# Time attention, band attention and GELU feed-forward, each with layer norm

A Trainium2 kernel in Tile, and a series of changes to it. Each change is traced through the code, then its result is given.

`fold` folds the norm weights into the projections and computes a flag; `tc.If(bounded > 0)` then picks `bounded_path`, whose softmax needs no maximum, or `shifted_path`, which subtracts it. The bounded path runs a list of groups as a software pipeline: all `OverTime` groups first, then runs of eight `OverBands` and eight `FeedForward` groups, and step `n` works on stages of groups from `n + 11` down to `n - 2`. `InOrder` pins the tensor, vector, scalar and gpsimd instructions to program order, and Tile adds the waits between engines. PSUM is held as eight tags `ps0` to `ps7` with one slot each; time steps name their banks through `self.banks` and `Attention.place`, other steps take them from the rotating `next_bank`. Tiles of 32-row blocks are transposed by the vector engine and a trip through DRAM, in `turn` and `fetch`.

## The inputs

The reference program's inputs, by name, type and shape:

~~~text
x: float32 [2, 256, 128, 128]
L0_conv_ln_t_w: float32 [128]
L0_conv_ln_t_b: float32 [128]
L0_conv_t_wi: float32 [384, 128]
L0_conv_t_bi: float32 [384]
L0_conv_t_wo: float32 [128, 128]
L0_conv_t_bo: float32 [128]
L0_conv_ln_f_w: float32 [128]
L0_conv_ln_f_b: float32 [128]
L0_conv_f_wi: float32 [384, 128]
L0_conv_f_bi: float32 [384]
L0_conv_f_wo: float32 [128, 128]
L0_conv_f_bo: float32 [128]
L0_conv_ln_n_w: float32 [128]
L0_conv_ln_n_b: float32 [128]
L0_conv_w1: float32 [512, 128]
L0_conv_b1: float32 [512]
L0_conv_w2: float32 [128, 512]
L0_conv_b2: float32 [128]
~~~

## The kernel

This version passes the check below.

~~~python
import math
from contextlib import ExitStack
from functools import partial
import concourse.bass as bass
import concourse.tile as tile
from concourse import mybir
from concourse.masks import make_identity
from concourse._compat import with_exitstack
F32 = mybir.dt.float32
BF16 = mybir.dt.bfloat16
I32 = mybir.dt.int32
AF = mybir.ActivationFunctionType
ALU = mybir.AluOpType
AX = mybir.AxisListType
PSUM = bass.MemoryType.PSUM
DRAM = bass.MemoryType.DRAM
P = 128
H = 4
D = 32
BAND = 16
EPS = 1e-5
NEG = -1e38
NT = 4
GA = 8
GB = 16
RUN = 32
SAFE = 30.0
LARGE = 1e20
EXP_SET = "natural_log_exp_and_others"
class Consts:
    pass
def load_constants(ctx, tc, x, t_wiT, t_woT, f_wiT, f_woT, w1T, w2T, cols, rows):
    nc = tc.nc
    B, T, FB, C = x.shape
    k = Consts()
    k.NI = w1T.shape[1] // P
    const = ctx.enter_context(tc.tile_pool(name="const", bufs=1))
    k.const = const
    k.cols = const.tile([P, 16], F32, name="cols_sb")
    nc.sync.dma_start(k.cols, cols)
    k.rows = const.tile([P, 3, C], F32, name="rows_sb")
    for i in range(3):
        nc.sync.dma_start(k.rows[:, i, :], rows[i : i + 1, :].partition_broadcast(P).squeeze(1))
    def weight(src, n, name):
        t = const.tile([P, n], F32, name=name)
        nc.scalar.dma_start(t, src)
        return t
    k.wiT = (weight(t_wiT, 3 * C, "t_wiT_sb"), weight(f_wiT, 3 * C, "f_wiT_sb"))
    k.woT = (weight(t_woT, C, "t_woT_sb"), weight(f_woT, C, "f_woT_sb"))
    k.w1T = weight(w1T, k.NI * P, "w1T_sb")
    k.w2T = const.tile([P, k.NI, C], F32, name="w2T_sb")
    nc.scalar.dma_start(k.w2T, w2T.rearrange("(j p) c -> p j c", p=P))
    k.ident = const.tile([P, P], F32, name="ident")
    make_identity(nc, k.ident)
    k.mhalf = const.tile([P, NT], F32, name="mhalf")
    nc.vector.memset(k.mhalf, -0.5)
    dram = ctx.enter_context(tc.tile_pool(name="dram", bufs=1, space=DRAM))
    k.x1 = [dram.tile([T, FB, C], F32, name=f"x1_{b}") for b in range(B)]
    return k
def shifted_path(tc, k, x, out):
    nc = tc.nc
    B, T, FB, C = x.shape
    NI = k.NI
    NC_T = T // P
    scale = 1.0 / math.sqrt(D)
    with ExitStack() as ctx:
        gconst = ctx.enter_context(tc.tile_pool(name="gconst", bufs=1))
        xpool = ctx.enter_context(tc.tile_pool(name="gx", bufs=3))
        work = ctx.enter_context(tc.tile_pool(name="gwork", bufs=3))
        small = ctx.enter_context(tc.tile_pool(name="gsmall", bufs=6))
        ps_s = ctx.enter_context(tc.tile_pool(name="gps_s", bufs=2, space=PSUM))
        ps = ctx.enter_context(tc.tile_pool(name="gps", bufs=4, space=PSUM))
        ident_b = gconst.tile([P, P], BF16, name="ident_b")
        nc.vector.tensor_copy(ident_b, k.ident)
        mask_t = gconst.tile([P, 3, P], BF16, name="mask_t")
        nc.gpsimd.memset(mask_t, 0.0)
        for n in (0, 2):
            nc.gpsimd.affine_select(
                out=mask_t[:, n, :], in_=mask_t[:, n, :], compare_op=ALU.is_ge, fill=NEG, base=0,
                pattern=[[-1, P]], channel_multiplier=1,
            )
        mask_f = gconst.tile([P, NT, P], BF16, name="mask_f")
        nc.gpsimd.memset(mask_f, 0.0)
        for s in (1, -1):
            nc.gpsimd.affine_select(
                out=mask_f, in_=mask_f, compare_op=ALU.is_ge, fill=NEG, base=BAND,
                pattern=[[0, NT], [-s, P]], channel_multiplier=s,
            )
        bqs = []
        for i in (2, 7):
            t = gconst.tile([P, 1], F32, name=f"bqs{i}")
            nc.vector.tensor_scalar_mul(t, k.cols[:, i : i + 1], scale)
            bqs.append(t)
        def col(i):
            return k.cols[:, i : i + 1]
        def norm_transposed(src, w_col, b_col):
            stats = small.tile([P, NT, 6], F32, name="stats")
            mv = small.tile([P, NT, 2], F32, name="mv")
            for i in range(NT):
                nc.vector.bn_stats(stats[:, i, :], src(i))
                nc.vector.bn_aggr(mv[:, i, :], stats[:, i, :])
            rstd = small.tile([P, NT], F32, name="rstd")
            nc.gpsimd.tensor_scalar(rstd, mv[:, :, 1], EPS, None, ALU.add)
            nc.gpsimd.tensor_tensor(rstd, rstd, k.mhalf, ALU.pow)
            xh = work.tile([P, NT, C], F32, name="xh")
            xp = ps.tile([P, NT * P], F32, name="xp", tag="ps")
            for i in range(NT):
                nc.vector.tensor_scalar(
                    xh[:, i, :], src(i), mv[:, i, 0:1], rstd[:, i : i + 1], ALU.subtract, ALU.mult
                )
                nc.tensor.transpose(xp[:, i * P : (i + 1) * P], xh[:, i, :], k.ident)
            xnT = work.tile([P, NT * P], F32, name="xnT")
            nc.scalar.activation(xnT, xp, AF.Identity, bias=col(b_col), scale=col(w_col))
            return xnT
        def attention(src, dst, which, banks, mask, exp_after):
            c0 = 5 * which
            xnT = norm_transposed(src, c0, c0 + 1)
            wi, wo = k.wiT[which], k.woT[which]
            qp = ps.tile([P, NT * P], F32, name="qp", tag="ps")
            nc.tensor.matmul(qp, wi[:, 0:C], xnT, start=True, stop=True)
            qT = work.tile([P, NT * P], F32, name="qT")
            nc.scalar.activation(qT, qp, AF.Identity, bias=bqs[which], scale=scale)
            kp = ps.tile([P, NT * P], F32, name="kp", tag="ps")
            nc.tensor.matmul(kp, wi[:, C : 2 * C], xnT, start=True, stop=True)
            kT = work.tile([P, NT * P], F32, name="kT")
            nc.scalar.activation(kT, kp, AF.Identity, bias=col(c0 + 3), scale=1.0)
            vp = ps.tile([P, NT, C], F32, name="vp", tag="ps")
            for i in range(NT):
                nc.tensor.matmul(
                    vp[:, i], xnT[:, i * P : (i + 1) * P], wi[:, 2 * C : 3 * C], start=True, stop=True
                )
            v = work.tile([P, NT, C], F32, name="v")
            nc.vector.tensor_copy(v, vp)
            pT = {}
            for bi, (rows_, _) in enumerate(banks):
                nb = sum(len(ks) for _, _, ks in rows_)
                nr = len(rows_)
                for hp in range(H // 2):
                    sp = ps_s.tile([P, 2, 512], F32, name="sp")
                    for j in range(2):
                        nc.tensor.matmul(
                            sp[:, j, 0 : nb * P], ident_b, mask.rearrange("p a b -> p (a b)"),
                            start=True, stop=False,
                        )
                    for ri, (qi, n, ks) in enumerate(rows_):
                        for j in range(2):
                            r = slice((2 * hp + j) * D, (2 * hp + j + 1) * D)
                            nc.tensor.matmul(
                                sp[:, j, n * P : (n + len(ks)) * P],
                                qT[r, qi * P : (qi + 1) * P],
                                kT[r, ks[0] * P : (ks[-1] + 1) * P],
                                start=False, stop=(ri == nr - 1),
                            )
                    nmax = small.tile([P, 2, nr], F32, name="nmax")
                    if nr == nb:
                        nc.vector.tensor_reduce(
                            nmax, sp[:, :, 0 : nb * P].rearrange("p j (n k) -> p j n k", k=P),
                            AX.X, ALU.max, negate=True,
                        )
                    else:
                        for ri, (_, n, ks) in enumerate(rows_):
                            nc.vector.tensor_reduce(
                                nmax[:, :, ri : ri + 1], sp[:, :, n * P : (n + len(ks)) * P],
                                AX.X, ALU.max, negate=True,
                            )
                    p = work.tile([P, 2, nb * P], F32, name="p", tag="p")
                    rsum = small.tile([P, 2, nr], F32, name="rsum")
                    for j in range(2):
                        for ri, (_, n, ks) in enumerate(rows_):
                            e = nc.scalar.activation(
                                p[:, j, n * P : (n + len(ks)) * P],
                                sp[:, j, n * P : (n + len(ks)) * P],
                                AF.Exp, bias=nmax[:, j, ri : ri + 1], scale=1.0,
                                accum_out=rsum[:, j, ri : ri + 1],
                            )
                            order_act(e, exp_after)
                            last_exp[0] = e.ins
                    nc.vector.reciprocal(rsum, rsum)
                    if nr == nb:
                        pv = p.rearrange("p j (n k) -> p (j n) k", k=P)
                        nc.gpsimd.tensor_tensor(
                            pv, pv,
                            rsum.rearrange("p j n -> p (j n)").unsqueeze(2).to_broadcast([P, 2 * nb, P]),
                            ALU.mult,
                        )
                    else:
                        for ri, (_, n, ks) in enumerate(rows_):
                            pv = p[:, :, n * P : (n + len(ks)) * P]
                            nc.gpsimd.tensor_tensor(
                                pv, pv, rsum[:, :, ri : ri + 1].to_broadcast([P, 2, len(ks) * P]),
                                ALU.mult,
                            )
                    for j in range(2):
                        tp = ps.tile([P, 512], F32, name="tp", tag="ps")
                        for n in range(nb):
                            nc.tensor.transpose(
                                tp[:, n * P : (n + 1) * P], p[:, j, n * P : (n + 1) * P], k.ident
                            )
                        t = work.tile([P, nb * P], F32, name="pT", tag="pT", bufs=6)
                        if j == 0:
                            nc.vector.tensor_copy(t, tp[:, 0 : nb * P])
                        else:
                            nc.scalar.copy(t, tp[:, 0 : nb * P])
                        pT[bi, 2 * hp + j] = t
            op = ps.tile([P, NT * P], F32, name="op", tag="ps")
            for bi, (_, cols_) in enumerate(banks):
                for c, (ki, n, m, qi) in enumerate(cols_):
                    first = c == 0 or qi >= cols_[c - 1][3] + cols_[c - 1][2]
                    last = c == len(cols_) - 1 or cols_[c + 1][3] >= qi + m
                    for h in range(H):
                        r = slice(h * D, (h + 1) * D)
                        nc.tensor.matmul(
                            op[r, qi * P : (qi + m) * P], v[:, ki, r], pT[bi, h][:, n * P : (n + m) * P],
                            start=first, stop=last,
                        )
            oT = work.tile([P, NT * P], F32, name="oT")
            nc.scalar.activation(oT, op, AF.Identity, bias=col(c0 + 4), scale=1.0)
            yp = ps.tile([P, NT, C], F32, name="yp", tag="ps")
            for i in range(NT):
                nc.tensor.matmul(yp[:, i], oT[:, i * P : (i + 1) * P], wo, start=True, stop=True)
            nc.vector.tensor_tensor(dst, yp, dst, ALU.add)
        last_exp = [None]
        last_gelu = [None]
        def order_act(ins, after):
            if after is not None:
                tc.add_manual_dep(
                    ins.ins, after.name,
                    mybir.DependencyInfo(mybir.DependencyClass.NoSync, mybir.DependencyReason.DATA),
                    reason="activation tables",
                )
        seq_per = NT // NC_T
        banks_t = []
        for s in range(seq_per):
            a = s * NC_T
            banks_t.append(([(a, 0, [a]), (a + 1, 1, [a, a + 1])], [(a, 0, 2, a), (a + 1, 2, 1, a + 1)]))
        for b in range(B):
            xv = x[b].rearrange("(o p) f c -> p o f c", p=P)
            x1v = k.x1[b].rearrange("(o p) f c -> p o f c", p=P)
            for f0 in range(0, FB, GA):
                xt = xpool.tile([P, GA, NC_T, C], F32, name="xt", tag="x")
                for o in range(NC_T):
                    nc.sync.dma_start(xt[:, :, o, :], xv[:, o, f0 : f0 + GA, :])
                for g in range(0, GA, seq_per):
                    cur = xt[:, g : g + seq_per].rearrange("p f o c -> p (f o) c")
                    rd = work.tile([P, NT, C], F32, name="rd")
                    nc.gpsimd.tensor_tensor(
                        rd, cur, k.rows[:, 0:1, :].to_broadcast([P, NT, C]), ALU.add
                    )
                    attention(lambda i: cur[:, i, :], rd, 0, banks_t, mask_t, None)
                    for o in range(NC_T):
                        nc.sync.dma_start(
                            x1v[:, o, f0 + g : f0 + g + seq_per, :],
                            rd.rearrange("p (f o) c -> p f o c", o=NC_T)[:, :, o, :],
                        )
        banks_f = [([(i, i, [i]) for i in range(NT)], [(i, i, 1, i) for i in range(NT)])]
        for b in range(B):
            x1v = k.x1[b].rearrange("t f c -> f t c")
            outv = out[b].rearrange("t f c -> f t c")
            for t0 in range(0, T, GB):
                xt = xpool.tile([P, GB, C], F32, name="xb", tag="x")
                nc.sync.dma_start(xt, x1v[:, t0 : t0 + GB, :])
                x2 = xpool.tile([P, GB, C], F32, name="x2", tag="x2", bufs=2)
                nc.gpsimd.tensor_tensor(
                    x2, xt, k.rows[:, 1:2, :].to_broadcast([P, GB, C]), ALU.add
                )
                after = last_gelu[0]
                for g in range(0, GB, NT):
                    attention(
                        lambda i: xt[:, g + i, :], x2[:, g : g + NT, :], 1, banks_f, mask_f, after
                    )
                after = last_exp[0]
                for g in range(0, GB, NT):
                    cur = x2[:, g : g + NT, :]
                    xnT = norm_transposed(lambda i: cur[:, i, :], 10, 11)
                    hT = work.tile([P, NI, NT * P], F32, name="hT", bufs=2)
                    for j in range(NI):
                        hp_ = ps.tile([P, NT * P], F32, name="hp", tag="ps")
                        nc.tensor.matmul(hp_, k.w1T[:, j * P : (j + 1) * P], xnT, start=True, stop=True)
                        e = nc.scalar.activation(hT[:, j, :], hp_, AF.Gelu, bias=col(12 + j), scale=1.0)
                        order_act(e, after)
                        last_gelu[0] = e.ins
                    res = work.tile([P, NT, C], F32, name="res")
                    nc.gpsimd.tensor_tensor(
                        res, cur, k.rows[:, 2:3, :].to_broadcast([P, NT, C]), ALU.add
                    )
                    zp = ps.tile([P, NT, C], F32, name="zp", tag="ps")
                    for i in range(NT):
                        for j in range(NI):
                            nc.tensor.matmul(
                                zp[:, i], hT[:, j, i * P : (i + 1) * P], k.w2T[:, j, :],
                                start=(j == 0), stop=(j == NI - 1),
                            )
                    nc.vector.tensor_tensor(res, zp, res, ALU.add)
                    nc.sync.dma_start(outv[:, t0 + g : t0 + g + NT, :], res)
def fold(tc, k):
    nc = tc.nc
    const = k.const
    C = P
    scale = 1.0 / math.sqrt(D)
    def col(i):
        return k.cols[:, i : i + 1]
    k.ones = const.tile([P, P], F32, name="ones")
    nc.vector.memset(k.ones, 1.0)
    k.wf, k.wn, k.bq, k.orow = [], [], [], []
    tests = const.tile([P, 6], F32, name="tests")
    with tc.tile_pool(name="foldp", bufs=2) as fp, tc.tile_pool(name="foldps", bufs=1, space=PSUM) as pp:
        for a in range(2):
            c0 = 5 * a
            wi, wo = k.wiT[a], k.woT[a]
            bp = pp.tile([P, 2], F32, name="bp")
            nc.tensor.matmul(bp[:, 0:1], wi[:, 0:C], col(c0 + 1), start=True, stop=True)
            nc.tensor.matmul(bp[:, 1:2], wi[:, 2 * C : 3 * C], col(c0 + 1), start=True, stop=True)
            bq = const.tile([P, 1], F32, name=f"bq{a}")
            nc.vector.tensor_scalar(bq, bp[:, 0:1], col(c0 + 2), scale, ALU.add, ALU.mult)
            bv = fp.tile([P, 1], F32, name="bv")
            nc.vector.tensor_tensor(bv, bp[:, 1:2], col(c0 + 4), ALU.add)
            wf = const.tile([P, 3 * C], F32, name=f"wf{a}")
            nc.vector.tensor_scalar(wf[:, 0:C], wi[:, 0:C], col(c0), scale, ALU.mult, ALU.mult)
            nc.vector.tensor_scalar(wf[:, C : 3 * C], wi[:, C : 3 * C], col(c0), None, ALU.mult)
            wn = const.tile([P, C], F32, name=f"wn{a}")
            nc.vector.tensor_scalar(wn, wo, -1.0, None, ALU.mult)
            bvb = fp.tile([P, P], F32, name="bvb")
            nc.vector.tensor_scalar(bvb, k.ones, bv, None, ALU.mult)
            op = pp.tile([P, C], F32, name="op")
            nc.tensor.matmul(op, bvb, wo, start=True, stop=True)
            orow = const.tile([P, C], F32, name=f"orow{a}")
            nc.vector.tensor_tensor(orow, op, k.rows[:, a, :], ALU.add)
            brp = pp.tile([1, P], F32, name="brp")
            nc.tensor.matmul(brp, bq, k.ident, start=True, stop=True)
            br = fp.tile([1, P], F32, name="br")
            nc.vector.tensor_copy(br, brp)
            gq = pp.tile([P, P], F32, name="gq")
            nc.tensor.matmul(gq, wf[:, 0:C], wf[:, 0:C], start=True, stop=False)
            nc.tensor.matmul(gq, br, br, start=False, stop=True)
            gk = pp.tile([P, P], F32, name="gk")
            nc.tensor.matmul(gk, wf[:, C : 2 * C], wf[:, C : 2 * C], start=True, stop=True)
            gs = fp.tile([P, P], F32, name="gs")
            nc.vector.tensor_copy(gs, gq)
            nc.vector.tensor_tensor(gs, gk, gs, ALU.mult)
            for h in range(H):
                r = slice(h * D, (h + 1) * D)
                nc.vector.tensor_reduce(tests[r, 3 * a : 3 * a + 1], gs[r, r], AX.X, ALU.add)
            for j, w in ((1, wf[:, 2 * C : 3 * C]), (2, wo)):
                sq = fp.tile([P, P], F32, name="sq")
                nc.vector.tensor_tensor(sq, w, w, ALU.mult)
                nc.vector.tensor_reduce(tests[:, 3 * a + j : 3 * a + j + 1], sq, AX.X, ALU.add)
            k.wf.append(wf)
            k.wn.append(wn)
            k.bq.append(bq)
            k.orow.append(orow)
        b1p = pp.tile([P, k.NI], F32, name="b1p")
        for j in range(k.NI):
            nc.tensor.matmul(
                b1p[:, j : j + 1], k.w1T[:, j * P : (j + 1) * P], col(11), start=True, stop=True
            )
        k.b1 = const.tile([P, k.NI], F32, name="b1")
        nc.vector.tensor_tensor(k.b1, b1p, k.cols[:, 12 : 12 + k.NI], ALU.add)
        k.w1f = const.tile([P, k.NI * P], F32, name="w1f")
        nc.vector.tensor_scalar(k.w1f, k.w1T, col(10), None, ALU.mult)
        tp = pp.tile([P, 6], F32, name="tp")
        nc.tensor.matmul(tp, k.ones, tests, start=True, stop=True)
        ok = fp.tile([P, 6], F32, name="ok")
        for a in range(2):
            nc.vector.tensor_scalar(
                ok[:, 3 * a : 3 * a + 1], tp[:, 3 * a : 3 * a + 1], SAFE * SAFE / (C * (C + 1)), None, ALU.is_le
            )
            nc.vector.tensor_scalar(
                ok[:, 3 * a + 1 : 3 * a + 3], tp[:, 3 * a + 1 : 3 * a + 3], LARGE, None, ALU.is_le
            )
        allok = fp.tile([P, 1], F32, name="allok")
        nc.vector.tensor_reduce(allok, ok, AX.X, ALU.min)
        flag = const.tile([P, 1], I32, name="flag")
        nc.vector.tensor_copy(flag, allok)
    return nc.values_load(flag[0:1, 0:1], min_val=0, max_val=1)
def by_rows(t):
    return t.rearrange("p (t i q) -> p i t q", i=NT, q=D)
def by_tile(t):
    return t.rearrange("p (i t q) -> p i t q", i=NT, q=D)
class Group:
    def __init__(self, path, src, dst, before=None, store=None):
        self.path, self.src, self.dst = path, src, dst
        self.before, self.store = before, store
    def load(self):
        if self.before is not None:
            self.before()
    def bias(self):
        pass
    def statistics(self):
        path, vector = self.path, self.path.vector
        self.mv = path.small.tile([P, NT, 2], F32, name="mv", bufs=16)
        stats = path.small.tile([P, NT, 6], F32, name="stats")
        for i in range(NT):
            vector.bn_stats(stats[:, i, :], self.src()[:, i, :])
        for i in range(NT):
            vector.bn_aggr(self.mv[:, i, :], stats[:, i, :])
    def root(self):
        path, gpsimd = self.path, self.path.gpsimd
        self.rstd = path.small.tile([P, NT], F32, name="rstd", bufs=16)
        gpsimd.tensor_scalar(self.rstd, self.mv[:, :, 1], EPS, None, ALU.add)
        gpsimd.tensor_tensor(self.rstd, self.rstd, path.k.mhalf, ALU.pow)
    def root_by_scalar(self):
        path, vector = self.path, self.path.vector
        var = self.mv[:, :, 1]
        ln = path.small.tile([P, NT], F32, name="lnv")
        path.scalar.activation(ln, var, AF.Ln, bias=path.eps)
        y = path.small.tile([P, NT], F32, name="y")
        path.scalar.activation(y, ln, AF.Exp, scale=-0.5)
        t = path.small.tile([P, NT], F32, name="vy")
        vector.scalar_tensor_tensor(t, var, EPS, y, ALU.add, ALU.mult)
        vector.scalar_tensor_tensor(t, t, -0.5, y, ALU.mult, ALU.mult)
        self.rstd = path.small.tile([P, NT], F32, name="rstd", bufs=16)
        vector.scalar_tensor_tensor(self.rstd, t, 1.5, y, ALU.add, ALU.mult)
    def normalize(self):
        path, vector = self.path, self.path.vector
        self.xh = path.work.tile([P, NT, P], F32, name="xh", bufs=2)
        for i in range(NT):
            vector.tensor_scalar(
                self.xh[:, i, :], self.src()[:, i, :], self.mv[:, i, 0:1], self.rstd[:, i : i + 1],
                ALU.subtract, ALU.mult,
            )
    def turn(self):
        path = self.path
        z = path.work.tile([P, H, P], F32, name="z", bufs=2)
        path.vector.transpose(
            z.rearrange("p c (t q) -> p c t q", q=D), self.xh.rearrange("p t (c q) -> p c t q", q=D)
        )
        self.turned = path.dram.tile([H, D, NT, P], F32, name="turned")
        for i in range(NT):
            path.nc.sync.dma_start(self.turned[:, :, i, :].rearrange("c a x -> a c x"), z[rows_of(i)])
    def fetch(self):
        path = self.path
        self.xnT = path.work.tile([P, NT * P], F32, name="xnT")
        path.nc.sync.dma_start(self.xnT, self.turned.rearrange("c a i x -> (c a) (i x)"))
    def first_half(self):
        pass
    def first_function(self):
        pass
    def first_mask(self):
        pass
    def second_half(self):
        pass
    def second_function(self):
        pass
    def second_mask(self):
        pass
    def queries_keys(self):
        pass
    def take_query(self):
        pass
    def take_key(self):
        pass
    def values(self):
        pass
    def take_values(self):
        pass
    def weigh(self):
        pass
    def invert(self):
        pass
    def divide(self):
        pass
    def output(self):
        pass
    def finish(self):
        pass
class Attention(Group):
    which = None
    place = {}
    def bias(self):
        self.path.gpsimd.tensor_tensor(
            self.dst(), self.src(), self.path.k.orow[self.which].unsqueeze(1).to_broadcast([P, NT, P]), ALU.add
        )
    def queries_keys(self):
        path = self.path
        wf = path.k.wf[self.which]
        self.qp = path.bank([P, NT * P], "qp", self.place.get("qp"))
        product(path, self.qp, wf[:, 0:P], self.xnT)
        self.kp = path.bank([P, NT * P], "kp", self.place.get("kp"))
        product(path, self.kp, wf[:, P : 2 * P], self.xnT)
    def take_query(self):
        path = self.path
        self.qT = path.work.tile([P, NT * P], F32, name="qT")
        path.scalar.activation(self.qT, self.qp, AF.Identity, bias=path.k.bq[self.which], scale=1.0)
    def take_key(self):
        path = self.path
        self.kT = path.work.tile([P, NT * P], F32, name="kT")
        path.scalar.copy(self.kT, self.kp)
    def values(self):
        path = self.path
        wv = path.k.wf[self.which][:, 2 * P : 3 * P]
        self.vp = path.bank([P, NT, P], "vp", self.place.get("vp"))
        for i in range(NT):
            product(path, self.vp[:, i], self.xnT[:, i * P : (i + 1) * P], wv)
    def take_values(self):
        path = self.path
        self.v = path.work.tile([P, NT, P], F32, name="v", bufs=4)
        path.scalar.copy(self.v, self.vp)
    def invert(self):
        path = self.path
        ln = path.work.tile([P, NT * P], F32, name="ln", bufs=2)
        path.scalar.activation(ln, self.rp, AF.Ln)
        self.r0 = path.work.tile([P, NT * P], F32, name="r0", bufs=2)
        path.scalar.activation(self.r0, ln, AF.Exp, scale=-1.0)
    def invert_exactly(self):
        self.r0 = None
        self.r = self.path.work.tile([P, NT * P], F32, name="ln", bufs=2)
        self.path.vector.reciprocal(self.r, self.rp)
    def divide(self):
        path, vector = self.path, self.path.vector
        if self.r0 is None:
            self.oT = path.work.tile([P, NT * P], F32, name="oT", bufs=2)
            u = path.work.tile([P, NT * P], F32, name="u", bufs=2)
            vector.tensor_tensor(by_rows(u), by_tile(self.op), by_tile(self.r), ALU.mult)
            vector.tensor_scalar(self.oT, u, -1.0, None, ALU.mult)
            return
        t = path.work.tile([P, NT * P], F32, name="t", bufs=2)
        vector.tensor_tensor(by_rows(t), by_tile(self.rp), by_tile(self.r0), ALU.mult)
        u = path.work.tile([P, NT * P], F32, name="u", bufs=2)
        vector.tensor_tensor(by_rows(u), by_tile(self.op), by_tile(self.r0), ALU.mult)
        self.oT = path.work.tile([P, NT * P], F32, name="oT", bufs=2)
        vector.scalar_tensor_tensor(self.oT, t, 2.0, u, ALU.subtract, ALU.mult)
    def output(self):
        path = self.path
        self.yp = path.bank([P, NT, P], "yp", self.place.get("yp"))
        for i in range(NT):
            product(path, self.yp[:, i], self.oT[:, i * P : (i + 1) * P], path.k.wn[self.which])
    def finish(self):
        self.path.vector.tensor_tensor(self.dst(), self.yp, self.dst(), ALU.add)
        if self.store is not None:
            self.store()
def rows_of(h):
    return slice(h * D, (h + 1) * D)
def product(path, out, weights, x):
    if not path.by_columns:
        path.tensor.matmul(out, weights, x, start=True, stop=True)
        return
    for c in range(P // D):
        path.tensor.matmul(out[rows_of(c)], weights[:, rows_of(c)], x, start=True, stop=True)
class OverTime(Attention):
    which = 0
    early, late = (1, 2), (0, 3)
    def first_tiles(self):
        path = self.path
        self.p0 = path.work.tile([P, 2, H, 2 * P], F32, name="p0", tag="p", bufs=3)
        self.s0 = {h: path.bank([P, 2, 2 * P], "sp", path.banks[f"a{h}"]) for h in range(H)}
    def second_tiles(self):
        path = self.path
        self.p1 = path.work.tile([P, 2, H, 2, P], F32, name="p1", tag="h", bufs=2)
        self.s1 = {h: path.bank([P, 2, P], "sp", path.banks[f"b{h}"]) for h in range(H)}
    def first_scores(self, h, s):
        r, a = rows_of(h), 2 * s * P
        self.path.tensor.matmul(
            self.s0[h][:, s], self.kT[r, a : a + P], self.qT[r, a : a + 2 * P], start=True, stop=True
        )
    def second_scores(self, h, s):
        r, a = rows_of(h), (2 * s + 1) * P
        self.path.tensor.matmul(
            self.s1[h][:, s], self.kT[r, a : a + P], self.qT[r, a : a + P], start=True, stop=True
        )
    def first_weights(self, heads):
        for h in heads:
            self.path.scalar.activation(self.p0[:, :, h], self.s0[h], AF.Exp)
    def second_weights(self, heads):
        for h in heads:
            self.path.scalar.activation(self.p1[:, :, h, 0], self.s1[h], AF.Exp)
    def mask(self, blk):
        path = self.path
        path.gpsimd.affine_select(
            out=blk, in_=blk, compare_op=ALU.is_ge, fill=path.zero, base=0,
            pattern=[[0, 2], [0, H], [1, P]], channel_multiplier=-1,
        )
    def mask_first(self):
        self.mask(self.p0[:, :, :, 0:P])
    def mask_second(self):
        self.mask(self.p1[:, :, :, 0])
    def add(self, s):
        self.path.gpsimd.tensor_tensor(self.p1[:, s, :, 1], self.p1[:, s, :, 0], self.p0[:, s, :, P : 2 * P], ALU.add)
    def weigh(self):
        path, v = self.path, self.v
        rp = path.bank([P, 2, 2, P], "rp", self.place.get("rp"))
        for n in range(2):
            for h in range(H):
                w = self.p1[:, :, h, 1] if n else self.p0[:, :, h, 0:P]
                path.tensor.matmul(rp[rows_of(h), :, n], path.k.ones[:, 0:D], w, start=True, stop=True)
        op = path.bank([P, 2, 2 * P], "op", self.place.get("op"))
        for s in range(2):
            for h in range(H):
                r = rows_of(h)
                path.tensor.matmul(op[r, s, :], v[:, 2 * s, r], self.p0[:, s, h], start=True, stop=False)
            for h in range(H):
                r = rows_of(h)
                path.tensor.matmul(
                    op[r, s, P : 2 * P], v[:, 2 * s + 1, r], self.p1[:, s, h, 0], start=False, stop=True
                )
        self.op = op.rearrange("p s q -> p (s q)")
        self.rp = rp.rearrange("p s n q -> p (s n q)")
def time_scores(old, new):
    if new is not None:
        new.first_tiles()
    if old is not None:
        old.second_tiles()
    for h, second, s in (
        (0, 1, 0), (1, 0, 0), (2, 0, 0), (3, 1, 0), (0, 1, 1), (3, 1, 1), (0, 0, 0), (3, 0, 0),
        (1, 0, 1), (2, 0, 1), (0, 0, 1), (3, 0, 1), (1, 1, 0), (2, 1, 0), (1, 1, 1), (2, 1, 1),
    ):
        if second and old is not None:
            old.second_scores(h, s)
        if not second and new is not None:
            new.first_scores(h, s)
class OverBands(Attention):
    which = 1
    by_vector = 1
    def scores(self, heads):
        path = self.path
        self.sp = {h: path.bank([P, NT * P], "sp") for h in heads}
        for i in range(NT):
            c = slice(i * P, (i + 1) * P)
            for h in heads:
                r = rows_of(h)
                path.tensor.matmul(self.sp[h][:, c], self.kT[r, c], self.qT[r, c], start=True, stop=True)
    def first_function(self):
        for h in range(H):
            self.path.scalar.activation(self.p[:, h].rearrange("p i q -> p (i q)"), self.sp[h], AF.Exp)
    def first_mask(self):
        path = self.path
        for h in range(H - self.by_vector):
            blk = self.p[:, h]
            for s in (1, -1):
                path.gpsimd.affine_select(
                    out=blk, in_=blk, compare_op=ALU.is_ge, fill=path.zero, base=BAND,
                    pattern=[[0, NT], [-s, P]], channel_multiplier=s,
                )
    def second_mask(self):
        path = self.path
        for h in range(H - self.by_vector, H):
            blk = self.p[:, h]
            path.vector.tensor_tensor(blk, blk, path.band.unsqueeze(1).to_broadcast([P, NT, P]), ALU.mult)
    def first_half(self):
        self.p = self.path.work.tile([P, H, NT, P], F32, name="pf", tag="p", bufs=3)
        self.scores(range(H))
    def weigh(self):
        path = self.path
        self.rp = path.bank([P, NT * P], "rp")
        for h in range(H):
            path.tensor.matmul(
                self.rp[rows_of(h), :], path.k.ones[:, 0:D], self.p[:, h].rearrange("p i q -> p (i q)"),
                start=True, stop=True,
            )
        self.op = path.bank([P, NT * P], "op")
        for i in range(NT):
            c = slice(i * P, (i + 1) * P)
            for h in range(H):
                r = rows_of(h)
                path.tensor.matmul(self.op[r, c], self.v[:, i, r], self.p[:, h, i, :], start=True, stop=True)
class FeedForward(Group):
    def bias(self):
        path = self.path
        path.gpsimd.tensor_tensor(
            self.dst(), self.src(), path.k.rows[:, 2:3, :].to_broadcast([P, NT, P]), ALU.add
        )
    def hidden(self, js):
        path = self.path
        for j in js:
            self.hp[j] = path.bank([P, NT * P], "hp")
            path.tensor.matmul(self.hp[j], path.k.w1f[:, j * P : (j + 1) * P], self.xnT, start=True, stop=True)
    def gelus(self, js):
        path = self.path
        for j in js:
            path.scalar.activation(
                by_rows(self.hT[:, j, :]), by_tile(self.hp[j]), AF.Gelu,
                bias=path.k.b1[:, j : j + 1], scale=1.0,
            )
    def first_half(self):
        self.hp = {}
        self.hT = self.path.work.tile([P, self.path.k.NI, NT * P], F32, name="hT", tag="h", bufs=2)
        self.hidden((0, 1))
    def first_function(self):
        self.gelus((0, 1))
    def second_half(self):
        self.hidden((2, 3))
    def second_function(self):
        self.gelus((2, 3))
    def weigh(self):
        path, NI = self.path, self.path.k.NI
        self.zp = path.bank([P, NT, P], "zp")
        for i in range(NT):
            for j in range(NI):
                path.tensor.matmul(
                    self.zp[:, i], self.hT[:, j, i * P : (i + 1) * P], path.k.w2T[:, j, :],
                    start=(j == 0), stop=(j == NI - 1),
                )
    def divide(self):
        self.path.vector.tensor_tensor(self.dst(), self.zp, self.dst(), ALU.add)
        self.store()
class InOrder:
    def __init__(self, tc, engine):
        self.tc, self.engine = tc, engine
    def __getattr__(self, name):
        emit = getattr(self.engine, name)
        def pinned(*args, **kwargs):
            return self.tc.keep_in_program_order(emit(*args, **kwargs))
        return pinned
class BoundedPath:
    def __init__(self, ctx, tc, k):
        self.tc, self.nc, self.k = tc, tc.nc, k
        self.xpool = ctx.enter_context(tc.tile_pool(name="xpool", bufs=3))
        self.work = ctx.enter_context(tc.tile_pool(name="work", bufs=3))
        self.small = ctx.enter_context(tc.tile_pool(name="small", bufs=6))
        self.ps = ctx.enter_context(tc.tile_pool(name="ps", bufs=1, space=PSUM))
        self.next_bank = 0
        self.banks = dict(zip(("a1", "a2", "b0", "b3", "a0", "a3", "b1", "b2"), range(8)))
        self.tensor, self.vector = InOrder(tc, tc.nc.tensor), InOrder(tc, tc.nc.vector)
        self.scalar, self.gpsimd = InOrder(tc, tc.nc.scalar), InOrder(tc, tc.nc.gpsimd)
        self.dram = ctx.enter_context(tc.tile_pool(name="turns", bufs=3, space=DRAM))
        self.zero = 0.0
        once = ctx.enter_context(tc.tile_pool(name="once", bufs=1))
        self.eps = once.tile([P, 1], F32, name="eps")
        tc.nc.vector.memset(self.eps, EPS)
        self.band = once.tile([P, P], F32, name="band")
        tc.nc.gpsimd.memset(self.band, 1.0)
        for s in (1, -1):
            tc.nc.gpsimd.affine_select(
                out=self.band, in_=self.band, compare_op=ALU.is_ge, fill=0.0, base=BAND,
                pattern=[[-s, P]], channel_multiplier=s,
            )
    def bank(self, shape, name, i=None):
        if i is None:
            i, self.next_bank = self.next_bank, (self.next_bank + 1) % 8
        return self.ps.tile(shape, F32, name=name, tag=f"ps{i}")
    @staticmethod
    def of_times(ap, i, f):
        o = ap.shape[0] // P
        return ap.rearrange("(o t q) f c -> o q t f c", o=o, q=D)[i % o][:, :, f]
    @staticmethod
    def of_bands(ap, a, n):
        return ap[a : a + n].rearrange("t (m q) c -> q (t m) c", q=D)
    def quad(self, held, name, bufs):
        held[name] = self.xpool.tile([P, NT, NT, P], F32, name=name, tag=name, bufs=bufs)
    def groups(self, x, out):
        nc, k = self.nc, self.k
        B, T, FB, C = x.shape
        NC_T = T // P
        for b in range(B):
            for f0 in range(0, FB, GA):
                held = {}
                def load(g, f0=f0, b=b, held=held):
                    if g == 0:
                        self.quad(held, "x", 4)
                    for i in range(2 * g, min(2 * g + 2, NT)):
                        f = f0 + i // NC_T * NT
                        nc.sync.dma_start(held["x"][rows_of(i)], self.of_times(x[b], i, slice(f, f + NT)))
                def store(g, f0=f0, b=b, held=held):
                    for i in range(NT if g % 2 else 0):
                        f = f0 + i // NC_T * NT + g
                        nc.sync.dma_start(
                            self.of_times(k.x1[b], i, slice(f - 1, f + 1)), held["res"][rows_of(i), :, g - 1 : g + 1]
                        )
                def part(name, g, held=held):
                    if name == "res" and name not in held:
                        self.quad(held, "res", 2)
                    return held[name][:, :, g]
                for g in range(NT):
                    yield OverTime(self, partial(part, "x", g), partial(part, "res", g), partial(load, g), partial(store, g))
        for b in range(B):
            for r0 in range(0, T, RUN):
                run = []
                for t0 in range(r0, r0 + RUN, GB):
                    held = {}
                    def load(g, t0=t0, b=b, held=held):
                        if g == 0:
                            self.quad(held, "x", 4)
                            self.quad(held, "x2", 2 * RUN // GB)
                        for i in range(2 * g, min(2 * g + 2, NT)):
                            nc.sync.dma_start(
                                held["x"][rows_of(i)].rearrange("q g t c -> q (g t) c"),
                                self.of_bands(k.x1[b], t0 + NT * i, NT),
                            )
                    def store(g, t0=t0, b=b, held=held):
                        for i in range(NT if g % 2 else 0):
                            nc.sync.dma_start(
                                self.of_bands(out[b], t0 + NT * i + g - 1, 2),
                                held["res"][rows_of(i), g - 1 : g + 1].rearrange("q g t c -> q (g t) c"),
                            )
                    def part(name, g, held=held):
                        if name == "res" and name not in held:
                            self.quad(held, "res", 2)
                        return held[name][:, g]
                    run += [(g, part, load, store) for g in range(NT)]
                for g, part, load, _ in run:
                    yield OverBands(self, partial(part, "x", g), partial(part, "x2", g), partial(load, g))
                for g, part, _, store in run:
                    yield FeedForward(self, partial(part, "x2", g), partial(part, "res", g), None, partial(store, g))
    def run(self, x, out):
        groups = list(self.groups(x, out))
        def do(n, *names):
            if 0 <= n < len(groups):
                for name in names:
                    getattr(groups[n], name)()
        def at(n, kind):
            return 0 <= n < len(groups) and isinstance(groups[n], kind)
        def do_at(n, kind, *names):
            if at(n, kind):
                do(n, *names)
        A = RUN // NT
        self.scalar.preload_act_table_set(EXP_SET)
        for n in range(-11, len(groups) + 2):
            feeds = [at(n - 2 + i, FeedForward) for i in range(5)]
            bands = [at(n - 2 + i, OverBands) for i in range(5)]
            turn = feeds[2] and bands[1]
            old, new = (groups[i] if at(i, OverTime) else None for i in (n, n + 1))
            self.by_columns = at(n - 1, Attention)
            do(n + 11, "load")
            if bands[2] and feeds[1]:
                self.scalar.preload_act_table_set(EXP_SET)
            do_at(n + 4, FeedForward, "root")
            do(n, "first_half", "first_function", "first_mask")
            if old is not None or new is not None:
                time_scores(old, new)
                b = self.banks
                Attention.place = dict(rp=b["b0"], op=b["b3"], yp=b["a1"], qp=b["a2"], kp=b["b1"], vp=b["b2"])
            else:
                Attention.place = {}
            if old is not None:
                old.second_weights(old.late)
            if new is not None:
                new.first_weights(new.early)
            if old is not None:
                old.second_weights(old.early)
                old.mask_second()
                old.add(0)
            if turn:
                do(n, "second_half", "second_function")
            do_at(n + 3, OverTime, "fetch")
            do_at(n + 2, OverBands, "fetch")
            do_at(n + 1, FeedForward, "fetch")
            do_at(n + 2, FeedForward, "normalize", "turn")
            do_at(n + 3, OverBands, "normalize", "turn")
            do_at(n + 4, OverTime, "normalize", "turn")
            do_at(n + 5, OverTime, "statistics")
            if bands[2]:
                do(n, "second_mask")
            do(n - 1, "weigh")
            do(n - 1, "invert_exactly" if turn else "invert")
            if new is not None:
                new.first_weights(new.late)
                new.mask_first()
            if old is not None:
                old.add(1)
            if bands[2] or turn or old is not None:
                do(n - 2, "output", "finish")
            do(n - 1, "divide")
            do_at(n + 5, FeedForward, "statistics")
            if not turn:
                do(n, "second_half", "second_function")
            if not bands[2]:
                do(n, "second_mask", "bias")
                do_at(n + A, OverBands, "bias")
                if at(n - 1, FeedForward) and at(n - 2, OverBands):
                    do_at(n + A - 1, OverBands, "statistics", "root")
                if not turn:
                    do_at(n + A, OverBands, "statistics")
                    if not at(n, OverTime):
                        do_at(n + A, OverBands, "root")
            do_at(n + 2, OverTime, "queries_keys", "take_query", "take_key")
            do_at(n + 1, OverBands, "queries_keys", "take_query", "take_key")
            do_at(n + 5, OverTime, "root_by_scalar")
            if at(n - 1, OverTime):
                do_at(n + A - 1, OverBands, "root_by_scalar")
            if not bands[2] and not turn and old is None:
                do(n - 2, "output", "finish")
            do_at(n + 2, OverTime, "values", "take_values")
            do_at(n + 1, OverBands, "values", "take_values")
            if old is not None or new is not None:
                b = self.banks
                self.banks = dict(
                    a1=b["a1"], a2=b["a2"], b0=b["a0"], b3=b["a3"], a0=b["b0"], a3=b["b1"], b1=b["b3"], b2=b["b2"]
                )
def bounded_path(tc, k, x, out):
    with ExitStack() as ctx:
        BoundedPath(ctx, tc, k).run(x, out)
@with_exitstack
def conv_seq_kernel(
    ctx: ExitStack,
    tc: tile.TileContext,
    x: bass.AP,
    t_wiT: bass.AP,
    t_woT: bass.AP,
    f_wiT: bass.AP,
    f_woT: bass.AP,
    w1T: bass.AP,
    w2T: bass.AP,
    cols: bass.AP,
    rows: bass.AP,
    out: bass.AP,
):
    k = load_constants(ctx, tc, x, t_wiT, t_woT, f_wiT, f_woT, w1T, w2T, cols, rows)
    bounded = fold(tc, k)
    with tc.If(bounded > 0) as cmp:
        bounded_path(tc, k, x, out)
    with cmp.Else():
        shifted_path(tc, k, x, out)
def kernel(**inputs):
    import numpy as np
    import concourse.bacc as bacc
    from concourse.bass_utils import run_bass_kernel_spmd
    a = {k.removeprefix("L0_conv_"): np.asarray(v) for k, v in inputs.items()}
    C = a["x"].shape[-1]
    columns = []
    for k in ("t", "f"):
        columns += [a[f"ln_{k}_w"], a[f"ln_{k}_b"], *a[f"{k}_bi"].reshape(3, C)]
    columns += [a["ln_n_w"], a["ln_n_b"], *a["b1"].reshape(-1, C)]
    arrays = {
        "x": a["x"],
        "t_wiT": a["t_wi"].T,
        "t_woT": a["t_wo"].T,
        "f_wiT": a["f_wi"].T,
        "f_woT": a["f_wo"].T,
        "w1T": a["w1"].T,
        "w2T": a["w2"].T,
        "cols": np.stack(columns, axis=1),
        "rows": np.stack([a["t_bo"], a["f_bo"], a["b2"]]),
    }
    arrays = {f"in_{k}": np.ascontiguousarray(v) for k, v in arrays.items()}
    nc = bacc.Bacc("TRN2", target_bir_lowering=False, num_devices=1)
    args = [
        nc.dram_tensor(k, v.shape, mybir.dt.from_np(v.dtype), kind="ExternalInput").ap()
        for k, v in arrays.items()
    ]
    args.append(nc.dram_tensor("out", a["x"].shape, F32, kind="ExternalOutput").ap())
    with tile.TileContext(nc, schedule_with_timeline_sim=True) as tc:
        conv_seq_kernel(tc, *args)
    r = run_bass_kernel_spmd(nc, [arrays], core_ids=[0])
    return r.results[0]["out"]
~~~

## The check

Each version is built for the chip and then run in the instruction-level simulator with its race detector on. The run must end, and the outputs must be finite and agree with the reference within bounds. A version can fail by a data race (a PSUM bank conflict among them), a semaphore race, a deadlock, NaN or inf, wrong values, a read of memory that it has not written, or a refusal by the build. The simulator fills memory that was never written with NaN and refuses most reads of bytes that still belong to an earlier tile. Tile gives a tile its slot at its first write; tiles of one tag take their slots in the order in which the code first writes them, while other ready work may be reordered; a deadlock over slots is found when the kernel is built.

## Change 1, to the kernel above

~~~diff
--- before.py
+++ after.py
@@ -398,18 +398,6 @@
         self.rstd = path.small.tile([P, NT], F32, name="rstd", bufs=16)
         gpsimd.tensor_scalar(self.rstd, self.mv[:, :, 1], EPS, None, ALU.add)
         gpsimd.tensor_tensor(self.rstd, self.rstd, path.k.mhalf, ALU.pow)
-    def root_by_scalar(self):
-        path, vector = self.path, self.path.vector
-        var = self.mv[:, :, 1]
-        ln = path.small.tile([P, NT], F32, name="lnv")
-        path.scalar.activation(ln, var, AF.Ln, bias=path.eps)
-        y = path.small.tile([P, NT], F32, name="y")
-        path.scalar.activation(y, ln, AF.Exp, scale=-0.5)
-        t = path.small.tile([P, NT], F32, name="vy")
-        vector.scalar_tensor_tensor(t, var, EPS, y, ALU.add, ALU.mult)
-        vector.scalar_tensor_tensor(t, t, -0.5, y, ALU.mult, ALU.mult)
-        self.rstd = path.small.tile([P, NT], F32, name="rstd", bufs=16)
-        vector.scalar_tensor_tensor(self.rstd, t, 1.5, y, ALU.add, ALU.mult)
     def normalize(self):
         path, vector = self.path, self.path.vector
         self.xh = path.work.tile([P, NT, P], F32, name="xh", bufs=2)
@@ -442,6 +430,8 @@
     def second_function(self):
         pass
     def second_mask(self):
+        pass
+    def last_sum(self):
         pass
     def queries_keys(self):
         pass
@@ -539,6 +529,18 @@
 class OverTime(Attention):
     which = 0
     early, late = (1, 2), (0, 3)
+    def root(self):
+        path, vector = self.path, self.path.vector
+        var = self.mv[:, :, 1]
+        ln = path.small.tile([P, NT], F32, name="lnv")
+        path.scalar.activation(ln, var, AF.Ln, bias=path.eps)
+        y = path.small.tile([P, NT], F32, name="y")
+        path.scalar.activation(y, ln, AF.Exp, scale=-0.5)
+        t = path.small.tile([P, NT], F32, name="vy")
+        vector.scalar_tensor_tensor(t, var, EPS, y, ALU.add, ALU.mult)
+        vector.scalar_tensor_tensor(t, t, -0.5, y, ALU.mult, ALU.mult)
+        self.rstd = path.small.tile([P, NT], F32, name="rstd", bufs=16)
+        vector.scalar_tensor_tensor(self.rstd, t, 1.5, y, ALU.add, ALU.mult)
     def first_tiles(self):
         path = self.path
         self.p0 = path.work.tile([P, 2, H, 2 * P], F32, name="p0", tag="p", bufs=3)
@@ -560,8 +562,8 @@
     def first_weights(self, heads):
         for h in heads:
             self.path.scalar.activation(self.p0[:, :, h], self.s0[h], AF.Exp)
-    def second_weights(self, heads):
-        for h in heads:
+    def second_weights(self):
+        for h in self.late + self.early:
             self.path.scalar.activation(self.p1[:, :, h, 0], self.s1[h], AF.Exp)
     def mask(self, blk):
         path = self.path
@@ -573,16 +575,16 @@
         self.mask(self.p0[:, :, :, 0:P])
     def mask_second(self):
         self.mask(self.p1[:, :, :, 0])
-    def add(self, s):
-        self.path.gpsimd.tensor_tensor(self.p1[:, s, :, 1], self.p1[:, s, :, 0], self.p0[:, s, :, P : 2 * P], ALU.add)
+    def add(self, engine, s):
+        engine.tensor_tensor(self.p1[:, s, :, 1], self.p1[:, s, :, 0], self.p0[:, s, :, P : 2 * P], ALU.add)
     def weigh(self):
         path, v = self.path, self.v
-        rp = path.bank([P, 2, 2, P], "rp", self.place.get("rp"))
+        rp = path.bank([P, 2, 2, P], "rp", path.banks["a1"])
         for n in range(2):
             for h in range(H):
                 w = self.p1[:, :, h, 1] if n else self.p0[:, :, h, 0:P]
                 path.tensor.matmul(rp[rows_of(h), :, n], path.k.ones[:, 0:D], w, start=True, stop=True)
-        op = path.bank([P, 2, 2 * P], "op", self.place.get("op"))
+        op = path.bank([P, 2, 2 * P], "op", path.banks["a2"])
         for s in range(2):
             for h in range(H):
                 r = rows_of(h)
@@ -813,21 +815,19 @@
             if bands[2] and feeds[1]:
                 self.scalar.preload_act_table_set(EXP_SET)
             do_at(n + 4, FeedForward, "root")
+            do_at(n + 4, OverTime, "root")
             do(n, "first_half", "first_function", "first_mask")
             if old is not None or new is not None:
                 time_scores(old, new)
                 b = self.banks
-                Attention.place = dict(rp=b["b0"], op=b["b3"], yp=b["a1"], qp=b["a2"], kp=b["b1"], vp=b["b2"])
+                Attention.place = dict(yp=b["b0"], qp=b["b3"], kp=b["b1"], vp=b["b2"])
             else:
                 Attention.place = {}
-            if old is not None:
-                old.second_weights(old.late)
             if new is not None:
                 new.first_weights(new.early)
             if old is not None:
-                old.second_weights(old.early)
+                old.second_weights()
                 old.mask_second()
-                old.add(0)
             if turn:
                 do(n, "second_half", "second_function")
             do_at(n + 3, OverTime, "fetch")
@@ -845,7 +845,8 @@
                 new.first_weights(new.late)
                 new.mask_first()
             if old is not None:
-                old.add(1)
+                old.add(self.gpsimd, 0)
+                old.add(self.vector, 1)
             if bands[2] or turn or old is not None:
                 do(n - 2, "output", "finish")
             do(n - 1, "divide")
@@ -858,14 +859,9 @@
                 if at(n - 1, FeedForward) and at(n - 2, OverBands):
                     do_at(n + A - 1, OverBands, "statistics", "root")
                 if not turn:
-                    do_at(n + A, OverBands, "statistics")
-                    if not at(n, OverTime):
-                        do_at(n + A, OverBands, "root")
+                    do_at(n + A, OverBands, "statistics", "root")
             do_at(n + 2, OverTime, "queries_keys", "take_query", "take_key")
             do_at(n + 1, OverBands, "queries_keys", "take_query", "take_key")
-            do_at(n + 5, OverTime, "root_by_scalar")
-            if at(n - 1, OverTime):
-                do_at(n + A - 1, OverBands, "root_by_scalar")
             if not bands[2] and not turn and old is None:
                 do(n - 2, "output", "finish")
             do_at(n + 2, OverTime, "values", "take_values")
@@ -873,7 +869,7 @@
             if old is not None or new is not None:
                 b = self.banks
                 self.banks = dict(
-                    a1=b["a1"], a2=b["a2"], b0=b["a0"], b3=b["a3"], a0=b["b0"], a3=b["b1"], b1=b["b3"], b2=b["b2"]
+                    a0=b["a1"], b1=b["a2"], a1=b["b0"], a2=b["b3"], a3=b["b1"], b2=b["b2"], b0=b["a0"], b3=b["a3"]
                 )
 def bounded_path(tc, k, x, out):
     with ExitStack() as ctx:
~~~

The change makes the scalar-engine root `OverTime.root`, drops `root_by_scalar`, splits `add` between gpsimd and vector, fixes `rp` and `op` to banks `a1` and `a2`, and alters the bank rotation. Two things are to be checked: whether every bank's earlier tile can be released before its next tile's write is waited on, also where `OverBands` begins, and whether every group has `mv` and `rstd` before `normalize`.

Tags `ps0` to `ps7` have one slot each, and `InOrder` fixes each engine's order. In a time step `first_weights(new.early)` reads `a1` and `a2` before `weigh` writes `rp` and `op` there; `second_weights()` reads the `b` banks before `yp`, `qp`, `kp` and `vp` take them. `first_weights(new.late)` reads `a0` and `a3`, and `divide`, `finish` and the three takes read the other tiles within the step, so the rotation passes on eight distinct, released banks.

Let L be the last `OverTime` group. Step L+1 writes `yp` before `divide` frees `rp` and `op`, so their banks must differ. Step -2 draws banks 0 to 2 from `next_bank`, `sp` now draws 3 to 6, and `yp` draws 7. Bank 7 is `b2`, kept by `b2=b["b2"]`, so `a1` and `a2` never name it. Where `rp` or `op` reuses a bank of `sp`, `first_function` has read it before `weigh`. From step L+2 on, `sp`, `rp`, `op` and `yp` are seven consecutive draws, as in the kernel above.

Group m of `OverTime` has `statistics` in step m-5, and `root` ahead of `normalize` in m-4. `OverBands` has both in m-8, or in m-7 for a group skipped at `turn`, and normalizes in m-3. `FeedForward` uses m-5, m-4 and m-2.

Verdict: it passes the check.

Result: the version passed the check.

## Change 2, to the kernel above

~~~diff
--- before.py
+++ after.py
@@ -473,9 +473,9 @@
     def queries_keys(self):
         path = self.path
         wf = path.k.wf[self.which]
-        self.qp = path.bank([P, NT * P], "qp", self.place.get("qp"))
+        self.qp = path.bank([P, NT * P], "qp")
         product(path, self.qp, wf[:, 0:P], self.xnT)
-        self.kp = path.bank([P, NT * P], "kp", self.place.get("kp"))
+        self.kp = path.bank([P, NT * P], "kp")
         product(path, self.kp, wf[:, P : 2 * P], self.xnT)
     def take_query(self):
         path = self.path
@@ -488,7 +488,7 @@
     def values(self):
         path = self.path
         wv = path.k.wf[self.which][:, 2 * P : 3 * P]
-        self.vp = path.bank([P, NT, P], "vp", self.place.get("vp"))
+        self.vp = path.bank([P, NT, P], "vp")
         for i in range(NT):
             product(path, self.vp[:, i], self.xnT[:, i * P : (i + 1) * P], wv)
     def take_values(self):
@@ -573,8 +573,8 @@
         self.mask(self.p0[:, :, :, 0:P])
     def mask_second(self):
         self.mask(self.p1[:, :, :, 0])
-    def add(self, s):
-        self.path.gpsimd.tensor_tensor(self.p1[:, s, :, 1], self.p1[:, s, :, 0], self.p0[:, s, :, P : 2 * P], ALU.add)
+    def add(self, engine, s):
+        engine.tensor_tensor(self.p1[:, s, :, 1], self.p1[:, s, :, 0], self.p0[:, s, :, P : 2 * P], ALU.add)
     def weigh(self):
         path, v = self.path, self.v
         rp = path.bank([P, 2, 2, P], "rp", self.place.get("rp"))
@@ -827,7 +827,6 @@
             if old is not None:
                 old.second_weights(old.early)
                 old.mask_second()
-                old.add(0)
             if turn:
                 do(n, "second_half", "second_function")
             do_at(n + 3, OverTime, "fetch")
@@ -845,10 +844,14 @@
                 new.first_weights(new.late)
                 new.mask_first()
             if old is not None:
-                old.add(1)
+                old.add(self.gpsimd, 0)
+                old.add(self.vector, 1)
             if bands[2] or turn or old is not None:
                 do(n - 2, "output", "finish")
             do(n - 1, "divide")
+            do_at(n + 5, OverTime, "root_by_scalar")
+            if at(n - 1, OverTime):
+                do_at(n + A - 1, OverBands, "root_by_scalar")
             do_at(n + 5, FeedForward, "statistics")
             if not turn:
                 do(n, "second_half", "second_function")
@@ -863,9 +866,6 @@
                         do_at(n + A, OverBands, "root")
             do_at(n + 2, OverTime, "queries_keys", "take_query", "take_key")
             do_at(n + 1, OverBands, "queries_keys", "take_query", "take_key")
-            do_at(n + 5, OverTime, "root_by_scalar")
-            if at(n - 1, OverTime):
-                do_at(n + A - 1, OverBands, "root_by_scalar")
             if not bands[2] and not turn and old is None:
                 do(n - 2, "output", "finish")
             do_at(n + 2, OverTime, "values", "take_values")
~~~

The change gives `qp`, `kp` and `vp` rotating banks instead of those in `place`, splits `add` between gpsimd and vector after `mask_first`, and moves `root_by_scalar` behind `divide`. Two things are to be checked: whether the rotating banks' previous tiles are all read by work issued ahead of `queries_keys` and `values`, and whether `mv` is complete for each group when `root_by_scalar` reads it.

In a time step `queries_keys` and `values` stand behind both `first_weights` calls, both `second_weights` calls, `finish` of n-2 and `divide` of n-1. Those are the last readers of `s0`, `s1`, `yp`, `rp` and `op`, so whichever three consecutive banks the counter gives, their earlier tiles are read by work ahead in program order. `take_query`, `take_key` and `take_values` read the new tiles before the next `time_scores`.

After the last `OverTime` group L, step L+1 writes `yp` before `divide` frees `rp` and `op`. There `place` is empty, and four `sp`, `rp`, `op` and `yp` draw seven consecutive banks, all different. Later draws are consecutive too, so the counter's starting value only renames banks.

`do_at(n + 5, OverTime, "statistics")` stands before `weigh`, and `root_by_scalar` for that group follows `divide` in the same step. An `OverBands` group m of the first run has `statistics` in step m-8 and `root_by_scalar` in m-7; its `normalize` is in m-3. Each `mv` is therefore complete when read.

Verdict: it passes the check.

Result: the version passed the check.

## Change 3, on top of change 2

~~~diff
--- before.py
+++ after.py
@@ -443,6 +443,8 @@
         pass
     def second_mask(self):
         pass
+    def last_sum(self):
+        pass
     def queries_keys(self):
         pass
     def take_query(self):
@@ -465,7 +467,6 @@
         pass
 class Attention(Group):
     which = None
-    place = {}
     def bias(self):
         self.path.gpsimd.tensor_tensor(
             self.dst(), self.src(), self.path.k.orow[self.which].unsqueeze(1).to_broadcast([P, NT, P]), ALU.add
@@ -473,9 +474,9 @@
     def queries_keys(self):
         path = self.path
         wf = path.k.wf[self.which]
-        self.qp = path.bank([P, NT * P], "qp")
+        self.qp = path.bank([P, NT * P], "qp", self.place.get("qp"))
         product(path, self.qp, wf[:, 0:P], self.xnT)
-        self.kp = path.bank([P, NT * P], "kp")
+        self.kp = path.bank([P, NT * P], "kp", self.place.get("kp"))
         product(path, self.kp, wf[:, P : 2 * P], self.xnT)
     def take_query(self):
         path = self.path
@@ -488,7 +489,7 @@
     def values(self):
         path = self.path
         wv = path.k.wf[self.which][:, 2 * P : 3 * P]
-        self.vp = path.bank([P, NT, P], "vp")
+        self.vp = path.bank([P, NT, P], "vp", self.place.get("vp"))
         for i in range(NT):
             product(path, self.vp[:, i], self.xnT[:, i * P : (i + 1) * P], wv)
     def take_values(self):
~~~

The change removes the class attribute `place = {}` from `Attention`, returns `qp`, `kp` and `vp` to banks from `place`, and adds an empty `last_sum`. Two things are to be checked: whether `run` assigns `Attention.place` before any method reads `self.place`, and whether the banks named for `qp`, `kp` and `vp` are released by earlier work and free again for the next `time_scores`.

Every step from n = -11 on passes the `if`/`else` that assigns `Attention.place`, a class attribute that `OverTime` and `OverBands` instances inherit. `self.place` is read in `queries_keys`, `values`, `output` and `OverTime.weigh`, all behind that assignment. Ahead of it run `load`, `root`, the first-half methods and, in a time step, `time_scores`, whose tiles name their banks through `path.banks`; `OverBands.scores`, which `first_half` calls, uses `path.bank([P, NT * P], "sp")` without `place`. No read meets a missing attribute, and nothing calls `last_sum`.

In a time step `qp` takes `a2`, `kp` `b1` and `vp` `b2`. `first_weights(new.early)` has read `a2`, and `second_weights(old.early)` has read `b1` and `b2`; `rp`, `op` and `yp` lie in `b0`, `b3` and `a1`. The takes read all three in the same step. The rotation keeps `a2` and `b2` and turns `b1` into `a3`, so the next `time_scores` writes released banks.

In the first `OverBands` step the counter stands at 3 from step -2: `sp` gets 3 to 6, `rp` 7, `op` 0, `yp` 1. So `yp`, written before `divide`, waits on neither `rp` nor `op`.

Verdict: it passes the check.

Result: the version passed the check.
